# One program-ordered chain for all SP-queue DMAs, with delayed stores, moved weight fetches and FFN weight preparation spread over the attention phase

A Trainium2 kernel in Tile, reviewed for correctness before it was run.

## The reference

~~~python
import numpy as np
import jax
import jax.numpy as jnp
def _softmax(x, axis=-1):
    return jax.nn.softmax(x, axis=axis)
def _gelu(x):
    return jax.nn.gelu(x, approximate=True)
def _silu(x):
    return jax.nn.silu(x)
def _sigmoid(x):
    return jax.nn.sigmoid(x)
def _layernorm(x, axis=-1, eps=1e-05):
    m = jnp.mean(x, axis=axis, keepdims=True)
    v = jnp.var(x, axis=axis, keepdims=True)
    return (x - m) / jnp.sqrt(v + eps)
def _scatter_add(tgt, idx, src, axis=0):
    return tgt.at[idx].add(src)
def _segment_sum(src, seg, n):
    return jax.ops.segment_sum(src, seg, n)
kernel_name = 'mk_sandwich_d1_jaxref_r8_cf1b76'
def setup_inputs(seed: int=0):
    np.random.seed(seed)
    _w = jnp.asarray
    def _L0_attn_setup():
        import jax, jax.numpy as jnp
        import numpy as np
        BATCH, SEQ, D_MODEL, N_HEADS, D_HEAD = (2, 256, 256, 16, 128)
        ATTN_SCALE = np.sqrt(D_HEAD).astype(np.float32)
        IGNORE = jnp.float32(-100000.0)
        key = jax.random.key(seed)
        ks = jax.random.split(key, 5)
        init = 1.0 / np.sqrt(D_MODEL)
        return {'x': jax.random.normal(ks[0], (BATCH, SEQ, D_MODEL), jnp.float32), 'W_Q': jax.random.normal(ks[1], (N_HEADS, D_MODEL, D_HEAD), jnp.float32) * init, 'W_K': jax.random.normal(ks[2], (N_HEADS, D_MODEL, D_HEAD), jnp.float32) * init, 'W_V': jax.random.normal(ks[3], (N_HEADS, D_MODEL, D_HEAD), jnp.float32) * init, 'W_O': jax.random.normal(ks[4], (N_HEADS, D_HEAD, D_MODEL), jnp.float32) * init, 'b_Q': jnp.zeros((N_HEADS, D_HEAD), jnp.float32), 'b_K': jnp.zeros((N_HEADS, D_HEAD), jnp.float32), 'b_V': jnp.zeros((N_HEADS, D_HEAD), jnp.float32), 'b_O': jnp.zeros((D_MODEL,), jnp.float32)}
    _L0_attn_in = _L0_attn_setup()
    def _L0_ffn_setup():
        import jax, jax.numpy as jnp
        import numpy as np
        BLOCK_SIZE = 32
        HIDDEN_SIZE = 256
        MLP_DIM = 2048
        NVFP4_LUT = jnp.array([0.0, 0.5, 1.0, 1.5, 2.0, 3.0, 4.0, 6.0, 0.0, -0.5, -1.0, -1.5, -2.0, -3.0, -4.0, -6.0], dtype=jnp.float32)
        def dequant_nvfp4(W_packed, scales, block=BLOCK_SIZE):
            N = W_packed.shape[0]
            low = W_packed & 15
            high = W_packed >> 4 & 15
            idx = jnp.stack([low, high], axis=-1).reshape(N, -1)
            vals = NVFP4_LUT[idx]
            K = vals.shape[1]
            vals = vals.reshape(N, K // block, block) * scales[:, :, None]
            return vals.reshape(N, K)
        key = jax.random.key(seed)
        ks = jax.random.split(key, 7)
        x = jax.random.normal(ks[0], (4, 32, HIDDEN_SIZE), dtype=jnp.float32)
        gate_W_packed = jax.random.randint(ks[1], (MLP_DIM, HIDDEN_SIZE // 2), 0, 32, dtype=jnp.int32)
        gate_scales = jax.random.uniform(ks[2], (MLP_DIM, HIDDEN_SIZE // BLOCK_SIZE), dtype=jnp.float32) * 0.1 + 0.001
        up_W_packed = jax.random.randint(ks[3], (MLP_DIM, HIDDEN_SIZE // 2), 0, 32, dtype=jnp.int32)
        up_scales = jax.random.uniform(ks[4], (MLP_DIM, HIDDEN_SIZE // BLOCK_SIZE), dtype=jnp.float32) * 0.1 + 0.001
        down_W_packed = jax.random.randint(ks[5], (HIDDEN_SIZE, MLP_DIM // 2), 0, 32, dtype=jnp.int32)
        down_scales = jax.random.uniform(ks[6], (HIDDEN_SIZE, MLP_DIM // BLOCK_SIZE), dtype=jnp.float32) * 0.1 + 0.001
        return {'x': x, 'gate_W_packed': gate_W_packed, 'gate_scales': gate_scales, 'up_W_packed': up_W_packed, 'up_scales': up_scales, 'down_W_packed': down_W_packed, 'down_scales': down_scales}
    _L0_ffn_in = _L0_ffn_setup()
    _d = {'L0_attn_x': _L0_attn_in['x'], 'L0_attn_W_Q': _L0_attn_in['W_Q'], 'L0_attn_W_K': _L0_attn_in['W_K'], 'L0_attn_W_V': _L0_attn_in['W_V'], 'L0_attn_W_O': _L0_attn_in['W_O'], 'L0_attn_b_Q': _L0_attn_in['b_Q'], 'L0_attn_b_K': _L0_attn_in['b_K'], 'L0_attn_b_V': _L0_attn_in['b_V'], 'L0_attn_b_O': _L0_attn_in['b_O'], 'L0_ffn_gate_W_packed': _L0_ffn_in['gate_W_packed'], 'L0_ffn_gate_scales': _L0_ffn_in['gate_scales'], 'L0_ffn_up_W_packed': _L0_ffn_in['up_W_packed'], 'L0_ffn_up_scales': _L0_ffn_in['up_scales'], 'L0_ffn_down_W_packed': _L0_ffn_in['down_W_packed'], 'L0_ffn_down_scales': _L0_ffn_in['down_scales']}
    _x0 = _d['L0_attn_x']
    _d['L0_attn_x'] = jax.random.normal(jax.random.fold_in(jax.random.key(seed), 1), (16, 256, 256), dtype=_x0.dtype)
    del _x0
    return _d
def reference(L0_attn_x, L0_attn_W_Q, L0_attn_W_K, L0_attn_W_V, L0_attn_W_O, L0_attn_b_Q, L0_attn_b_K, L0_attn_b_V, L0_attn_b_O, L0_ffn_gate_W_packed, L0_ffn_gate_scales, L0_ffn_up_W_packed, L0_ffn_up_scales, L0_ffn_down_W_packed, L0_ffn_down_scales):
    def _L0_attn_ref(x, W_Q, W_K, W_V, W_O, b_Q, b_K, b_V, b_O):
        import jax, jax.numpy as jnp
        import numpy as np
        BATCH, SEQ, D_MODEL, N_HEADS, D_HEAD = (2, 256, 256, 16, 128)
        ATTN_SCALE = np.sqrt(D_HEAD).astype(np.float32)
        IGNORE = jnp.float32(-100000.0)
        q = jnp.einsum('bpd,hde->bphe', x, W_Q) + b_Q
        k = jnp.einsum('bpd,hde->bphe', x, W_K) + b_K
        v = jnp.einsum('bpd,hde->bphe', x, W_V) + b_V
        scores = jnp.einsum('bqhe,bkhe->bhqk', q, k) / ATTN_SCALE
        S = x.shape[1]
        causal = jnp.tril(jnp.ones((S, S), bool))
        scores = jnp.where(causal, scores, IGNORE)
        attn = jax.nn.softmax(scores, axis=-1)
        z = jnp.einsum('bkhe,bhqk->bqhe', v, attn)
        out = jnp.einsum('bqhe,hed->bqd', z, W_O) + b_O
        return out
    def _L0_ffn_ref(x, gate_W_packed, gate_scales, up_W_packed, up_scales, down_W_packed, down_scales):
        import jax, jax.numpy as jnp
        import numpy as np
        BLOCK_SIZE = 32
        HIDDEN_SIZE = 256
        MLP_DIM = 2048
        NVFP4_LUT = jnp.array([0.0, 0.5, 1.0, 1.5, 2.0, 3.0, 4.0, 6.0, 0.0, -0.5, -1.0, -1.5, -2.0, -3.0, -4.0, -6.0], dtype=jnp.float32)
        def dequant_nvfp4(W_packed, scales, block=BLOCK_SIZE):
            N = W_packed.shape[0]
            low = W_packed & 15
            high = W_packed >> 4 & 15
            idx = jnp.stack([low, high], axis=-1).reshape(N, -1)
            vals = NVFP4_LUT[idx]
            K = vals.shape[1]
            vals = vals.reshape(N, K // block, block) * scales[:, :, None]
            return vals.reshape(N, K)
        B, S, H = x.shape
        xt = x.reshape(B * S, H)
        Wg = dequant_nvfp4(gate_W_packed, gate_scales)
        Wu = dequant_nvfp4(up_W_packed, up_scales)
        Wd = dequant_nvfp4(down_W_packed, down_scales)
        gate = jnp.einsum('th,nh->tn', xt, Wg)
        up = jnp.einsum('th,nh->tn', xt, Wu)
        gelu = jnp.tanh(0.7978845608028654 * (gate + 0.044715 * gate ** 3)) * gate * 0.5 + gate * 0.5
        inter = gelu * up
        out = jnp.einsum('tn,hn->th', inter, Wd)
        return out.reshape(B, S, H)
    x = L0_attn_x
    x = x + _layernorm(_L0_attn_ref(_layernorm(x, axis=-1), L0_attn_W_Q, L0_attn_W_K, L0_attn_W_V, L0_attn_W_O, L0_attn_b_Q, L0_attn_b_K, L0_attn_b_V, L0_attn_b_O), axis=-1)
    x = x + _layernorm(_L0_ffn_ref(_layernorm(x, axis=-1), L0_ffn_gate_W_packed, L0_ffn_gate_scales, L0_ffn_up_W_packed, L0_ffn_up_scales, L0_ffn_down_W_packed, L0_ffn_down_scales), axis=-1)
    return x
_drawn_inputs = setup_inputs
def setup_inputs(seed=0):
    import zlib
    import numpy as np
    out = dict(_drawn_inputs(seed))
    spreads = {'L0_attn_b_Q': (0.0, 0.1),
     'L0_attn_b_K': (0.0, 0.1),
     'L0_attn_b_V': (0.0, 0.1),
     'L0_attn_b_O': (0.0, 0.1)}
    factors = {}
    for name, (base, spread) in spreads.items():
        noise = np.random.default_rng([zlib.crc32(name.encode()), seed]).standard_normal(out[name].shape)
        drawn = base * np.exp(spread * noise) if base else spread * noise
        out[name] = jnp.asarray(drawn.astype(out[name].dtype))
    for name, factor in factors.items():
        out[name] = (out[name] * factor).astype(out[name].dtype)
    return out
~~~

## The kernel before

This version passed the check below.

~~~python
import math
from collections import deque
from contextlib import ExitStack
import concourse.bass as bass
import concourse.tile as tile
from concourse import mybir
from concourse._compat import with_exitstack
from concourse.masks import make_identity
F32 = mybir.dt.float32
F32R = mybir.dt.float32r
I32 = mybir.dt.int32
AF = mybir.ActivationFunctionType
ALU = mybir.AluOpType
B, S, D, H, E, FF = 16, 256, 256, 16, 128, 2048
P = 128
NT = B * S
TB = 512
NBLK = NT // TB
NG = 8
BIG = 1.0e30
EPS = 1e-5
@with_exitstack
def kernel_body(
    ctx: ExitStack,
    tc: tile.TileContext,
    x: bass.AP,
    wq: bass.AP,
    wk: bass.AP,
    wv: bass.AP,
    wo: bass.AP,
    bq: bass.AP,
    bk: bass.AP,
    bv: bass.AP,
    bo: bass.AP,
    gp: bass.AP,
    gs: bass.AP,
    up: bass.AP,
    us: bass.AP,
    dp: bass.AP,
    ds: bass.AP,
    out: bass.AP,
):
    nc = tc.nc
    qscale = -1.0 / math.sqrt(E)
    const = ctx.enter_context(tc.tile_pool(name="const", bufs=1))
    wp = ctx.enter_context(tc.tile_pool(name="w", bufs=2))
    work = ctx.enter_context(tc.tile_pool(name="work", bufs=2))
    small = ctx.enter_context(tc.tile_pool(name="small", bufs=3))
    dram = ctx.enter_context(tc.tile_pool(name="dram", bufs=1, space=bass.MemoryType.DRAM))
    ps = ctx.enter_context(tc.tile_pool(name="ps", bufs=1, space=bass.MemoryType.PSUM))
    def f(ap):
        return ap.bitcast(F32)
    ident = const.tile([P, P], F32, name="ident")
    make_identity(nc, ident)
    mask = const.tile([P, 2 * P], F32, name="mask")
    nc.gpsimd.memset(mask, 0.0)
    nc.gpsimd.affine_select(
        out=mask[:, P:], in_=mask[:, P:], pattern=[[-1, P]],
        compare_op=ALU.is_ge, fill=BIG, base=0, channel_multiplier=1,
    )
    mhalf = const.tile([P, 4], F32, name="mhalf")
    nc.gpsimd.memset(mhalf, -0.5)
    bqk = const.tile([P, 3, H], F32, name="bqk")
    bqs = const.tile([P, H], F32, name="bqs")
    bob = const.tile([P, D], F32, name="bob")
    x1d = dram.tile([NT, D], F32, name="x1d")
    XT = {}
    ready = set()
    urgent, idle = deque(), deque()
    turn = [0]
    marks = {}
    lag = [0]
    def front(ins):
        marks.setdefault(ins.ins.engine, deque(maxlen=2)).append(ins.ins)
    def step(jobs):
        while jobs:
            with ExitStack() as behind:
                for m in marks.values():
                    behind.enter_context(tc.issue_after(m[lag[0]]))
                try:
                    next(jobs[0])
                    return
                except StopIteration:
                    jobs.popleft()
    def tick(every=2, often=1):
        turn[0] += 1
        for _ in range(often):
            step(urgent)
        if turn[0] % every == 0:
            step(idle)
    def finish(jobs):
        while jobs:
            step(jobs)
    def await_(found, key):
        while key not in found:
            step(urgent if urgent else idle)
    def half(t, b, hf):
        r = b * TB + hf * S
        return t[r : r + S, :].rearrange("(t p) d -> p t d", p=P)
    pow_ins = []
    def ln_stats(srcs):
        n = len(srcs)
        st = small.tile([P, 4, 6], F32, tag="st", name="st")
        mv = small.tile([P, 4, 2], F32, tag="mv", name="mv")
        rs = small.tile([P, 4], F32, tag="rs", name="rs")
        for t in range(n):
            nc.vector.bn_stats(st[:, t, :], srcs[t])
        for t in range(n):
            nc.vector.bn_aggr(mv[:, t, :], st[:, t, :])
        nc.vector.tensor_scalar(rs[:, :n], mv[:, :n, 1], EPS, None, ALU.add)
        pow_ins[:] = [nc.gpsimd.tensor_tensor(rs[:, :n], rs[:, :n], mhalf[:, :n], ALU.pow)]
        return mv, rs
    def pairs_of_h(ap, out):
        return ap.rearrange("p (two h) -> p two h" if out else "p (h two) -> p two h", two=2)
    def ln_apply(dst, src, mv, rs, t):
        return nc.vector.tensor_scalar(dst, src, mv[:, t, 0:1], rs[:, t : t + 1], ALU.subtract, ALU.mult)
    def ln_shift(mv, rs, n):
        nb = small.tile([P, 4], F32, tag="nb", name="nb")
        nc.vector.scalar_tensor_tensor(nb[:, :n], mv[:, :n, 0], -1.0, rs[:, :n], ALU.mult, ALU.mult)
        return nb
    def ln_apply_act(dst, src, nb, rs, t):
        nc.scalar.activation(dst, src, AF.Identity, bias=nb[:, t : t + 1], scale=rs[:, t : t + 1])
    def x_load(src, b, hf):
        xs = work.tile([P, 2, D], F32, tag="xs", name="xs", bufs=4)
        nc.sync.dma_start(xs, half(src, b, hf))
        return xs
    def wide(name):
        return work.tile([P, 4, D], F32, tag="wide", name=name, bufs=4)
    def spread(hop, tr):
        to = hop.rearrange("(k j) a n -> a j k n", k=4)
        for a in range(4):
            nc.sync.dma_start(to[a], tr[32 * a : 32 * (a + 1)])
    def turn_tokens(hop, xn):
        tr = wide("xtr").rearrange("p a b -> p (a b)").rearrange("p (k m i) -> p k m i", k=4, m=8)
        for kt in range(2):
            nc.vector.transpose(
                tr[:, :, 4 * kt : 4 * kt + 4, :].rearrange("p k t i -> p t k i"),
                xn[:, :, kt * P : (kt + 1) * P].rearrange("p t (k j) -> p t k j", k=4),
            )
            yield
        spread(hop, tr.rearrange("p k m i -> p k (m i)"))
        yield
    def split_tokens(key, hop):
        xr = wide("xr")
        nc.sync.dma_start(xr, hop)
        xr = xr.rearrange("p a (m i) -> p m a i", m=8)
        for _ in range(5):
            yield
        xt = work.tile([P, 2, 2, TB], F32R, tag="xT", name="xT", bufs=4)
        for kt in range(2):
            src = xr[:, 4 * kt : 4 * kt + 4]
            hi, lo = (xt[:, h, kt, :].rearrange("p (t a i) -> p t a i", t=4, a=4) for h in range(2))
            nc.scalar.copy(hi, src)
            yield
            nc.gpsimd.tensor_tensor(lo, src, f(hi), ALU.subtract)
            yield
        XT[key] = xt
        ready.add(key)
    def ln1(b):
        xs = [x_load(x, b, hf) for hf in range(2)]
        yield
        yield
        mv, rs = ln_stats([xs[hf][:, t, :] for hf in range(2) for t in range(2)])
        yield
        yield
        yield
        xn = wide("xn")
        for t in range(4):
            ln_apply(xn[:, t, :], xs[t // 2][:, t % 2, :], mv, rs, t)
            yield
        hop = dram.tile([P, 4, 2 * P], F32, tag="xhop", name="xhop", bufs=2)
        yield from turn_tokens(hop, xn)
        yield from split_tokens((1, b), hop)
    def to_xT(b, hf, xn, tag):
        tp = ps.tile([P, 2, S], F32, tag=tag, name="tpx")
        for kt in range(2):
            for t in range(2):
                nc.tensor.transpose(
                    tp[:, kt, t * P : (t + 1) * P], xn[:, t, kt * P : (kt + 1) * P], ident
                )
        if hf == 0:
            XT[1, b] = work.tile([P, 2, 2, TB], F32R, tag="xT", name="xT", bufs=4)
        cols = slice(hf * S, (hf + 1) * S)
        hi, lo = XT[1, b][:, 0, :, cols], XT[1, b][:, 1, :, cols]
        nc.scalar.copy(hi, tp)
        return nc.vector.tensor_tensor(lo, tp, f(hi), ALU.subtract)
    def ln1_now(b):
        xs = [x_load(x, b, hf) for hf in range(2)]
        yield
        mvrs = [ln_stats([xs[hf][:, t, :] for t in range(2)]) for hf in range(2)]
        front(pow_ins[0])
        xn = wide("xn")
        for hf in range(2):
            for t in range(2):
                front(ln_apply(xn[:, 2 * hf + t, :], xs[hf][:, t, :], *mvrs[hf], t))
        w_split(0, "k")
        for hf in range(2):
            front(to_xT(b, hf, xn[:, 2 * hf : 2 * hf + 2, :], ("pk", "pq")[hf]))
        ready.add((1, b))
    W = {}
    RAW = {}
    WD = {}
    def w_raw(g, n):
        src = {"q": wq, "k": wk, "v": wv, "o": wo}[n]
        raw = work.tile([P, 512], F32, tag="raw", name=f"raw{n}", bufs=5)
        nc.sync.dma_start(raw, src[g])
        RAW[g, n] = raw
    def w_tile(n):
        return wp.tile([P, 2, 512], F32R, tag=f"w{n}", name=f"w{n}", bufs=2)
    def w_split(p, n):
        raw = RAW.pop((p, n))
        w = w_tile(n)
        c = qscale if n == "q" else 1.0
        nc.scalar.activation(w[:, 0], raw, AF.Copy, scale=c)
        if n in "vo":
            nc.gpsimd.tensor_tensor(w[:, 1], raw, f(w[:, 0]), ALU.subtract)
        else:
            nc.vector.scalar_tensor_tensor(w[:, 1], raw, c, f(w[:, 0]), ALU.mult, ALU.subtract)
        WD[p, n] = dram.tile([P, 2, 512], F32, name=f"w{n}{p}")
        nc.sync.dma_start(WD[p, n], f(w))
        if p + 1 < NG:
            w_raw(p + 1, n)
        W[p, n] = w.rearrange("p s (k c) -> p s k c", k=2)
    def split(p, n):
        w_split(p, n)
        yield
    def w_get(p, n):
        if p < NG:
            urgent.append(split(p, n))
        elif p < len(pairs):
            w = w_tile(n)
            nc.sync.dma_start(f(w), WD[p % NG, n])
            W[p, n] = w.rearrange("p s (k c) -> p s k c", k=2)
    MOVING_LAST = ((0, 0), (1, 0), (0, 1))
    STATIONARY_LAST = ((0, 0), (0, 1), (1, 0))
    def mm3(o, terms, passes=STATIONARY_LAST, start=True, stop=True, shared=False):
        todo = [(lhs(a), rhs(c)) for lhs, rhs in terms for a, c in passes]
        for i, (lhs, rhs) in enumerate(todo):
            nc.tensor.matmul(
                o, lhs, rhs, start=start and i == 0, stop=stop and i == len(todo) - 1, skip_group_check=shared
            )
    units = [(b, g, j) for b in range(NBLK) for g in range(NG) for j in range(2)]
    N = len(units)
    pairs = [(b, g) for b in range(NBLK) for g in range(NG)]
    Q, K, V, PR, PT, PH, Z, PO = {}, {}, {}, {}, {}, {}, {}, {}
    def st_qk(i):
        b, g, j = units[i]
        h = 2 * g + j
        await_(ready, (1, b))
        await_(W, (i // 2, "k"))
        await_(W, (i // 2, "q"))
        xt = XT[1, b]
        wk_, wq_ = W[i // 2, "k"], W[i // 2, "q"]
        cols = slice(j * E, (j + 1) * E)
        pk = ps.tile([P, TB], F32, tag="pk", name="pk")
        mm3(pk, [(lambda a, kt=kt: wk_[:, a, kt, cols], lambda c, kt=kt: xt[:, c, kt, :]) for kt in range(2)], MOVING_LAST)
        kh = work.tile([P, TB], F32R, tag="kh", name="kh")
        kl = work.tile([P, TB], F32R, tag="kl", name="kl")
        kr = work.tile([P, 2, P], F32, tag="kr", name="kr")
        bias = bqk[:, 1, h : h + 1]
        nc.scalar.activation(kh, pk, AF.Identity, bias=bias)
        nc.scalar.activation(kr, pk.rearrange("p (a c) -> p a c", a=2)[:, :, 0:P], AF.Identity, bias=bias)
        nc.vector.scalar_tensor_tensor(kl, pk, bias, f(kh), ALU.add, ALU.subtract)
        K[i] = (kh, kl, kr)
        pq = ps.tile([P, TB], F32, tag="pq", name="pq")
        mm3(pq, [(lambda a, kt=kt: wq_[:, a, kt, cols], lambda c, kt=kt: xt[:, c, kt, :]) for kt in range(2)], MOVING_LAST)
        qh = work.tile([P, 2, P], F32R, tag="qh", name="qh")
        ql = work.tile([P, 2, P], F32R, tag="ql", name="ql")
        qr = work.tile([P, 2, P], F32, tag="qr", name="qr")
        bias = bqs[:, h : h + 1]
        pq2 = pq.rearrange("p (a c) -> p a c", a=2)
        nc.scalar.activation(qh, pq2[:, :, P:], AF.Identity, bias=bias)
        front(nc.scalar.activation(qr, pq2[:, :, 0:P], AF.Identity, bias=bias))
        front(nc.vector.scalar_tensor_tensor(ql, pq2[:, :, P:], bias, f(qh), ALU.add, ALU.subtract))
        Q[i] = (qh, ql, qr)
    def st_v(p, hf):
        await_(W, (p, "v"))
        xt, w = XT[1, pairs[p][0]], W[p, "v"]
        pv = ps.tile([P, 2, 2 * E], F32, tag="pv", name="pv")
        for bi in range(2):
            tok = slice(bi * S + hf * P, bi * S + hf * P + P)
            mm3(pv[:, bi, :], [(lambda a, kt=kt: xt[:, a, kt, tok], lambda c, kt=kt: w[:, c, kt, :]) for kt in range(2)])
        if hf == 0:
            vh = work.tile([P, 2, 2 * E], F32R, tag="vh", name="vh")
            vl = work.tile([P, 2, 2 * E], F32R, tag="vl", name="vl")
            front(nc.scalar.copy(vh, pv))
            front(nc.vector.tensor_tensor(vl, pv, f(vh), ALU.subtract))
            V[p] = [vh, vl, None]
        else:
            vr = work.tile([P, 2, 2 * E], F32, tag="vr", name="vr")
            front(nc.scalar.copy(vr, pv))
            V[p][2] = vr
    def st_s(u):
        qh, ql, qr = Q.pop(u)
        kh, kl, kr = K.pop(u)
        pr = work.tile([P, 3, 2, P], F32, tag="pr", name="pr")
        mn = small.tile([P, 2, 2], F32, tag="mn", name="mn")
        sm = small.tile([P, 2, 2], F32, tag="sm", name="sm")
        rc = small.tile([P, 2, 2], F32, tag="rc", name="rc")
        for bi in range(2):
            sc = ps.tile([P, 3 * P], F32, tag="sc", name="sc", bufs=2)
            ks = slice(bi * S, (bi + 1) * S)
            nc.tensor.matmul(sc[:, 0:P], qr[:, bi, :], kr[:, bi, :], start=True, stop=True)
            mm3(sc[:, P:], [(lambda a: (qh, ql)[a][:, bi, :], lambda c: (kh, kl)[c][:, ks])])
            for q, cs in ((0, slice(0, P)), (1, slice(P, 3 * P))):
                nc.vector.tensor_tensor_reduce(
                    sc[:, cs], sc[:, cs], mask[:, 2 * P - (cs.stop - cs.start) :], scale=1.0, scalar=3.0e38,
                    op0=ALU.add, op1=ALU.min, accum_out=mn[:, bi, q : q + 1],
                )
            scb = sc.rearrange("p (a c) -> p a c", a=3)
            parts = ((0, slice(0, 1)), (1, slice(1, 3)))
            for q, cs in parts:
                front(
                    nc.scalar.activation(
                        pr[:, cs, bi, :], scb[:, cs, :], AF.Exp, bias=mn[:, bi, q : q + 1], scale=-1.0,
                        accum_out=sm[:, bi, q : q + 1],
                    )
                )
            front(nc.vector.reciprocal(rc[:, bi, :], sm[:, bi, :]))
            for q, cs in parts:
                nc.gpsimd.tensor_scalar(
                    pr[:, cs, bi, :], pr[:, cs, bi, :], rc[:, bi, q : q + 1], 1.0, ALU.mult, ALU.mult
                )
        PR[u] = pr
    def st_t(u):
        pr = PR.pop(u)
        tr = work.tile([P, 4, 6, 32], F32, tag="tr", name="tr")
        front(
            nc.vector.transpose(
                tr.rearrange("p k m i -> p m k i"), pr.rearrange("p c b (k j) -> p (c b) k j", k=4)
            )
        )
        hop = dram.tile([P, 4, 6 * 32], F32, tag="hop", name="hop", bufs=3)
        spread(hop, tr.rearrange("p k m i -> p k (m i)"))
        pt = work.tile([P, 4, 6, 32], F32, tag="pt", name="pt")
        nc.sync.dma_start(pt.rearrange("p a m i -> p a (m i)"), hop)
        PT[u] = pt
    def st_p(u):
        pt = PT.pop(u).rearrange("p a m i -> p m a i")
        ph = work.tile([P, 2, 2, P], F32R, tag="ph", name="ph")
        pl = work.tile([P, 2, 2, P], F32R, tag="pl", name="pl")
        pd = work.tile([P, 2, P], F32, tag="pd", name="pd")
        four = [t.rearrange("p c b (a i) -> p (c b) a i", a=4) for t in (ph, pl)]
        front(nc.scalar.copy(four[0], pt[:, 0:4]))
        nc.gpsimd.tensor_tensor(four[1], pt[:, 0:4], f(four[0]), ALU.subtract)
        front(nc.scalar.copy(pd.rearrange("p b (a i) -> p b a i", a=4), pt[:, 4:6]))
        PH[u] = (ph, pl, pd)
    def st_z(u):
        b, g, j = units[u]
        ph, pl, pd = PH.pop(u)
        vh, vl, vr = V[u // 2]
        e = slice(j * E, (j + 1) * E)
        pz = ps.tile([P, TB], F32, tag="pz", name="pz")
        for bi in range(2):
            o = pz[:, bi * S : (bi + 1) * S]
            mm3(o, [(lambda a: (vh, vl)[a][:, bi, e], lambda c: (ph, pl)[c][:, :, bi, :])], MOVING_LAST, stop=False)
            nc.tensor.matmul(o[:, P:], vr[:, bi, e], pd[:, bi, :], start=False, stop=True)
        zh = work.tile([P, TB], F32R, tag="zh", name="zh", bufs=3)
        zl = work.tile([P, TB], F32R, tag="zl", name="zl", bufs=3)
        bias = bqk[:, 2, 2 * g + j : 2 * g + j + 1]
        front(nc.scalar.activation(zh, pz, AF.Identity, bias=bias))
        front(nc.vector.scalar_tensor_tensor(zl, pz, bias, f(zh), ALU.add, ALU.subtract))
        Z[u] = (zh, zl)
    def st_o(p, half):
        b, g = pairs[p]
        await_(W, (p, "o"))
        w = W[p, "o"]
        z = [Z[2 * p + j] for j in range(2)]
        if g == 0:
            PO[b, half] = ps.tile([P, 2, D], F32, tag=f"po{half}", name="po")
        po = PO[b, half]
        for t in range(2):
            tok = slice((2 * half + t) * P, (2 * half + t + 1) * P)
            mm3(
                po[:, t, :], [(lambda a, j=j: z[j][a][:, tok], lambda c, j=j: w[:, c, j, :]) for j in range(2)],
                start=g == 0 and t == 0, stop=g == NG - 1, shared=True,
            )
        if g == NG - 1:
            if half == 0:
                PO[b] = wide("att")
            a = PO[b][:, 2 * half : 2 * half + 2, :]
            front(nc.vector.tensor_tensor(a, po, bob.unsqueeze(1).to_broadcast([P, 2, D]), ALU.add))
            if half == 1:
                urgent.append(mid(b, PO.pop(b)))
    HOP2 = {}
    def mid(b, att):
        a = [att[:, t, :] for t in range(4)]
        xs = [x_load(x, b, hf) for hf in range(2)]
        xt = [xs[t // 2][:, t % 2, :] for t in range(4)]
        mv, rs = ln_stats(a)
        yield
        yield
        for t in range(4):
            ln_apply(a[t], a[t], mv, rs, t)
            yield
            if t % 2:
                hf = t // 2
                nc.gpsimd.tensor_tensor(xs[hf], xs[hf], att[:, 2 * hf : 2 * hf + 2, :], ALU.add)
                nc.sync.dma_start(half(x1d, b, hf), xs[hf])
                yield
        mv, rs = ln_stats(xt)
        yield
        yield
        xn = wide("xn")
        for t in range(4):
            ln_apply(pairs_of_h(xn[:, t, :], True), pairs_of_h(xt[t], False), mv, rs, t)
            yield
        HOP2[b] = dram.tile([P, 4, 2 * P], F32, name=f"xhop{b}")
        yield from turn_tokens(HOP2[b], xn)
        ready.add((0, b))
    FW = {}
    FD = {}
    FSRC = {"g": (gp, gs), "u": (up, us), "d": (dp, ds)}
    def f_tile(n):
        return wp.tile([P, 2, 2, 256], F32R, tag=f"f{n}", name=f"w{n}", bufs=2)
    def f_make(g, n):
        psrc, ssrc = FSRC[n]
        def temp(dtype, name):
            return work.tile([P, 2, 256], dtype, tag="raw", name=name, bufs=5)
        ld = temp(F32, "ld")
        pk, sc = ld[:, 0, :].bitcast(I32), ld[:, 1, :]
        nc.sync.dma_start(pk, psrc[g])
        nc.sync.dma_start(sc, ssrc[g].unsqueeze(1).to_broadcast([8, 16, 256]))
        yield
        yield
        c, sg, t, v = temp(I32, "codes"), temp(F32, "sg"), temp(F32, "t"), temp(F32, "v")
        nc.vector.tensor_scalar(c[:, 0, :], pk, 15, None, ALU.bitwise_and)
        nc.vector.tensor_scalar(c[:, 1, :], pk, 4, 15, ALU.arith_shift_right, ALU.bitwise_and)
        nc.vector.tensor_scalar(sg, c, 8.0, -2.0, ALU.is_ge, ALU.mult)
        yield
        nc.vector.tensor_scalar(c, c, 7, None, ALU.bitwise_and)
        nc.vector.tensor_scalar(t, c, 4.0, 0.5, ALU.max, ALU.mult)
        yield
        nc.vector.scalar_tensor_tensor(v, c, 0.5, t, ALU.mult, ALU.add)
        nc.vector.tensor_scalar(t, c, 6.0, 8.0, ALU.max, ALU.subtract)
        nc.gpsimd.tensor_tensor(v, v, t, ALU.add)
        yield
        yield
        nc.vector.scalar_tensor_tensor(v, sg, 1.0, v, ALU.add, ALU.mult)
        nc.gpsimd.tensor_tensor(v, v, sc.unsqueeze(1).to_broadcast([P, 2, 256]), ALU.mult)
        yield
        yield
        w = f_tile(n)
        nc.scalar.copy(w[:, 0], v)
        nc.gpsimd.tensor_tensor(w[:, 1], v, f(w[:, 0]), ALU.subtract)
        FD[g, n] = dram.tile([P, 2, 2, 256], F32, name=f"f{n}{g}")
        nc.sync.dma_start(FD[g, n], f(w))
        FW[0, g, n] = w
        yield
    def f_get(sb, g, n):
        if sb == 0:
            idle.append(f_make(g, n))
        elif sb < NBLK // 2:
            w = f_tile(n)
            nc.sync.dma_start(f(w), FD[g, n])
            FW[sb, g, n] = w
    I = {}
    def st_gu(q, c):
        sb, g, bb = parts[q]
        b = 2 * sb + bb
        await_(ready, (2, b))
        for n in "gu":
            await_(FW, (sb, g, n))
        xt = XT[2, b]
        wg, wu = FW[sb, g, "g"], FW[sb, g, "u"]
        cols = slice(c * P, (c + 1) * P)
        pg = ps.tile([P, TB], F32, tag=("pk", "pq")[c], name="pg")
        mm3(pg, [(lambda a, kt=kt: wg[:, a, kt, cols], lambda s, kt=kt: xt[:, s, kt, :]) for kt in range(2)], MOVING_LAST)
        pu = ps.tile([P, TB], F32, tag="sc", name="pu", bufs=2)
        mm3(pu, [(lambda a, kt=kt: wu[:, a, kt, cols], lambda s, kt=kt: xt[:, s, kt, :]) for kt in range(2)], MOVING_LAST)
        ge = work.tile([P, TB], F32, tag="kh", name="ge")
        nc.scalar.activation(ge, pg, AF.Gelu_apprx_tanh)
        it = work.tile([P, TB], F32, tag="kl", name="it")
        nc.vector.tensor_tensor(it, pu, ge, ALU.mult)
        th, tl, bufs = (("zh", "zl", 3), ("ph", "pl", 2))[c]
        ih = work.tile([P, TB], F32R, tag=th, name="ih", bufs=bufs)
        il = work.tile([P, TB], F32R, tag=tl, name="il", bufs=bufs)
        front(nc.scalar.copy(ih, it))
        front(nc.vector.tensor_tensor(il, it, f(ih), ALU.subtract))
        I[q, c] = (ih, il)
    ACC = {}
    X1 = {}
    def st_d(q, halves, cs=(0, 1)):
        sb, g, bb = parts[q]
        b = 2 * sb + bb
        await_(FW, (sb, g, "d"))
        w = FW[sb, g, "d"]
        i = [I[q, c] for c in range(2)]
        for c in cs if len(cs) == 1 else ((0, 1),):
            c = (c,) if isinstance(c, int) else c
            for half in halves:
                if g == 0 and 0 in c:
                    ACC[b, half] = ps.tile([P, 2, D], F32, tag=(("po0", "po1"), ("pv", "pz"))[bb][half], name="pd")
                po = ACC[b, half]
                for t in range(2):
                    n = 2 * half + t
                    tok = slice(n * P, (n + 1) * P)
                    mm3(
                        po[:, t, :], [(lambda a, k=k: i[k][a][:, tok], lambda s, k=k: w[:, s, k, :]) for k in c],
                        start=g == 0 and t == 0 and 0 in c, stop=g == NG - 1 and 1 in c, shared=True,
                    )
                if g == NG - 1 and 1 in c:
                    a = work.tile([P, 2, D], F32, tag="fa", name="fa")
                    front(nc.vector.tensor_copy(a, po))
                    urgent.append(end(b, half, a))
    def end(b, half, a):
        r = b * TB + half * S
        xs = X1[b][half]
        mv, rs = ln_stats([a[:, t, :] for t in range(2)])
        yield
        yield
        nb = ln_shift(mv, rs, 2)
        for t in range(2):
            ln_apply_act(a[:, t, :], a[:, t, :], nb, rs, t)
        (nc.vector if b == NBLK - 1 else nc.gpsimd).tensor_tensor(xs, xs, a, ALU.add)
        nc.sync.dma_start(out[r : r + S, :].rearrange("(t p) d -> p t d", p=P), xs)
        yield
    def scale_bias():
        nc.gpsimd.tensor_scalar(bqs, bqk[:, 0, :], qscale, 1.0, ALU.mult, ALU.mult)
        yield
    first = ln1_now(0)
    next(first)
    for n in "kqvo":
        w_raw(0, n)
    nc.sync.dma_start(bqk[:, 0, :], bq)
    nc.sync.dma_start(bqk[:, 1, :], bk)
    nc.sync.dma_start(bqk[:, 2, :], bv)
    nc.sync.dma_start(bob, bo.unsqueeze(0).to_broadcast([P, D]))
    warm = ps.tile([P, 4, P], F32, tag="pz", name="warm")
    for n in range(24):
        nc.tensor.transpose(warm[:, n % 4, :], ident, ident)
    urgent.append(first)
    finish(urgent)
    urgent.append(scale_bias())
    for n in "qv":
        urgent.append(split(0, n))
    finish(urgent)
    for n in "kq":
        w_get(1, n)
    w_get(0, "o")
    w_get(1, "v")
    for i in range(-3, N + 1):
        p = i // 2
        odd = i % 2 == 1
        if p >= 0:
            if not odd and p < len(pairs):
                b, g = pairs[p]
                if g == 1 and b + 1 < NBLK:
                    urgent.append(ln1(b + 1))
                if b == NBLK - 1 and 1 <= g < 4:
                    f_get(0, 0, "gud"[g - 1])
                if b == NBLK - 1 and 4 <= g < 6:
                    urgent.append(split_tokens((2, g - 4), HOP2[g - 4]))
                for n in "kqv":
                    w_get(p + 2, n)
            if odd:
                w_get(p + 1, "o")
        if 0 <= i + 2 < N:
            st_s(i + 2)
            tick()
        fills = [None, None]
        if not odd and p - 1 >= 0:
            fills = [lambda hf=hf: st_o(p - 1, hf) for hf in range(2)]
        if odd and 0 <= p + 1 < len(pairs):
            fills = [lambda hf=hf: st_v(p + 1, hf) for hf in range(2)]
        if fills[0]:
            fills[0]()
            tick()
        if 0 <= i < N:
            st_z(i)
            tick()
        if i + 3 < N:
            st_qk(i + 3)
            tick()
            tick()
        if fills[1]:
            fills[1]()
            tick()
        if 0 <= i + 2 < N:
            st_t(i + 2)
        if 0 <= i + 1 < N:
            st_p(i + 1)
            tick()
    parts = [(sb, g, bb) for sb in range(NBLK // 2) for g in range(NG) for bb in range(2)]
    lag[0] = -1
    for q in range(len(parts) + 1):
        stages = []
        if q < len(parts):
            sb, g, bb = parts[q]
            if bb == 0:
                if g + 1 < NG:
                    for n in "gud":
                        f_get(sb, g + 1, n)
                else:
                    for n in "gud":
                        f_get(sb + 1, 0, n)
            if g == 3 and sb + 1 < NBLK // 2:
                b = 2 * sb + 2 + bb
                await_(ready, (0, b))
                urgent.append(split_tokens((2, b), HOP2[b]))
            if g == NG - 2:
                b = 2 * sb + bb
                X1[b] = [x_load(x1d, b, hf) for hf in range(2)]
            stages.extend((st_gu, (q, c)) for c in range(2))
        if 0 < q < len(parts):
            stages.extend((st_d, (q - 1, (hf,))) for hf in range(2))
            stages = [stages[n] for n in (0, 2, 1, 3)]
        elif q > 0:
            stages.extend((st_d, (q - 1, (0, 1), (c,))) for c in range(2))
        for st, args in stages:
            st(*args)
            tick(1, 2 if q < 2 or q >= len(parts) - 2 else 1)
    finish(urgent)
_OUTS = [((NT, D), "float32")]
def kernel(**inputs):
    import numpy as np
    import concourse.bacc as bacc
    from concourse.bass_utils import run_bass_kernel_spmd
    a = {n.removeprefix("L0_"): np.asarray(v) for n, v in inputs.items()}
    def heads(w):
        return w.reshape(NG, 2, 2, P, E).transpose(0, 3, 2, 1, 4).reshape(NG, P, 512)
    def rows(w):
        return w.reshape(NG, P, 2, P).transpose(0, 3, 2, 1).reshape(NG, P, 256)
    def row_scales(s):
        return s.reshape(NG, P, 2, 8).transpose(0, 3, 2, 1).reshape(NG, 8, 256)
    laid = {
        "x": a["attn_x"].reshape(NT, D),
        "wq": heads(a["attn_W_Q"]),
        "wk": heads(a["attn_W_K"]),
        "wv": heads(a["attn_W_V"]),
        "wo": a["attn_W_O"].reshape(NG, 2, E, D).transpose(0, 2, 1, 3).reshape(NG, P, 512),
        "bq": a["attn_b_Q"].T,
        "bk": a["attn_b_K"].T,
        "bv": a["attn_b_V"].T,
        "bo": a["attn_b_O"],
        "gp": rows(a["ffn_gate_W_packed"]),
        "gs": row_scales(a["ffn_gate_scales"]),
        "up": rows(a["ffn_up_W_packed"]),
        "us": row_scales(a["ffn_up_scales"]),
        "dp": a["ffn_down_W_packed"].reshape(D, NG, P).transpose(1, 2, 0),
        "ds": a["ffn_down_scales"].reshape(D, NG, 8).transpose(1, 2, 0),
    }
    nc = bacc.Bacc("TRN2", target_bir_lowering=False, num_devices=1, dynamic_dma_scratch_size=1024)
    arrays, args = {}, []
    for name, v in laid.items():
        v = np.ascontiguousarray(v)
        arrays[f"in_{name}"] = v
        args.append(nc.dram_tensor(f"in_{name}", v.shape, mybir.dt.from_np(v.dtype), kind="ExternalInput").ap())
    for i, (shape, dtype) in enumerate(_OUTS):
        dt = mybir.dt.from_np(np.dtype(dtype))
        args.append(nc.dram_tensor(f"out_{i}", shape, dt, kind="ExternalOutput").ap())
    with tile.TileContext(nc) as tc:
        kernel_body(tc, *args)
    r = run_bass_kernel_spmd(nc, [arrays], core_ids=[0])
    return r.results[0]["out_0"].reshape(B, S, D)
~~~

## The change

The kernel issues all its DMAs from SP. This version passes each through `dma()`, which places it behind the previous one with `tc.issue_after`, so the queue follows code order. To keep the head of that queue from stalling, stores are written some steps after their data is produced, and loads are requested only after the last reader of the slot they will take. FFN weight dequantisation becomes a long idle job starting in block 1, and every FFN pass then reloads the finished weights from DRAM.

~~~diff
--- before.py
+++ after.py
@@ -65,8 +65,15 @@
     bob = const.tile([P, D], F32, name="bob")
     x1d = dram.tile([NT, D], F32, name="x1d")
     XT = {}
     ready = set()
+    queue = [None]
+    def dma(dst, src):
+        if queue[0] is None:
+            queue[0] = nc.sync.dma_start(dst, src).ins
+            return
+        with tc.issue_after(queue[0]):
+            queue[0] = nc.sync.dma_start(dst, src).ins
     urgent, idle = deque(), deque()
     turn = [0]
     marks = {}
     lag = [0]
@@ -81,10 +88,16 @@
                     next(jobs[0])
                     return
                 except StopIteration:
                     jobs.popleft()
+    late = deque()
+    def overdue(now):
+        while late and late[0][0] <= now:
+            _, do, args = late.popleft()
+            do(*args)
     def tick(every=2, often=1):
         turn[0] += 1
+        overdue(turn[0])
         for _ in range(often):
             step(urgent)
         if turn[0] % every == 0:
             step(idle)
@@ -121,31 +134,34 @@
     def ln_apply_act(dst, src, nb, rs, t):
         nc.scalar.activation(dst, src, AF.Identity, bias=nb[:, t : t + 1], scale=rs[:, t : t + 1])
     def x_load(src, b, hf):
         xs = work.tile([P, 2, D], F32, tag="xs", name="xs", bufs=4)
-        nc.sync.dma_start(xs, half(src, b, hf))
+        dma(xs, half(src, b, hf))
         return xs
     def wide(name):
         return work.tile([P, 4, D], F32, tag="wide", name=name, bufs=4)
     def spread(hop, tr):
         to = hop.rearrange("(k j) a n -> a j k n", k=4)
         for a in range(4):
-            nc.sync.dma_start(to[a], tr[32 * a : 32 * (a + 1)])
+            dma(to[a], tr[32 * a : 32 * (a + 1)])
     def turn_tokens(hop, xn):
         tr = wide("xtr").rearrange("p a b -> p (a b)").rearrange("p (k m i) -> p k m i", k=4, m=8)
         for kt in range(2):
             nc.vector.transpose(
                 tr[:, :, 4 * kt : 4 * kt + 4, :].rearrange("p k t i -> p t k i"),
                 xn[:, :, kt * P : (kt + 1) * P].rearrange("p t (k j) -> p t k j", k=4),
             )
             yield
+        for _ in range(6):
+            yield
         spread(hop, tr.rearrange("p k m i -> p k (m i)"))
-        yield
+        for _ in range(2):
+            yield
     def split_tokens(key, hop):
         xr = wide("xr")
-        nc.sync.dma_start(xr, hop)
+        dma(xr, hop)
         xr = xr.rearrange("p a (m i) -> p m a i", m=8)
-        for _ in range(5):
+        for _ in range(7):
             yield
         xt = work.tile([P, 2, 2, TB], F32R, tag="xT", name="xT", bufs=4)
         for kt in range(2):
             src = xr[:, 4 * kt : 4 * kt + 4]
@@ -202,9 +218,9 @@
     WD = {}
     def w_raw(g, n):
         src = {"q": wq, "k": wk, "v": wv, "o": wo}[n]
         raw = work.tile([P, 512], F32, tag="raw", name=f"raw{n}", bufs=5)
-        nc.sync.dma_start(raw, src[g])
+        dma(raw, src[g])
         RAW[g, n] = raw
     def w_tile(n):
         return wp.tile([P, 2, 512], F32R, tag=f"w{n}", name=f"w{n}", bufs=2)
     def w_split(p, n):
@@ -215,22 +231,25 @@
         if n in "vo":
             nc.gpsimd.tensor_tensor(w[:, 1], raw, f(w[:, 0]), ALU.subtract)
         else:
             nc.vector.scalar_tensor_tensor(w[:, 1], raw, c, f(w[:, 0]), ALU.mult, ALU.subtract)
-        WD[p, n] = dram.tile([P, 2, 512], F32, name=f"w{n}{p}")
-        nc.sync.dma_start(WD[p, n], f(w))
+        W[p, n] = w.rearrange("p s (k c) -> p s k c", k=2)
         if p + 1 < NG:
             w_raw(p + 1, n)
-        W[p, n] = w.rearrange("p s (k c) -> p s k c", k=2)
+        late.append((turn[0] + 6, w_keep, (p, n, w)))
+    def w_keep(p, n, w):
+        WD[p, n] = dram.tile([P, 2, 512], F32, name=f"w{n}{p}")
+        dma(WD[p, n], f(w))
     def split(p, n):
         w_split(p, n)
         yield
     def w_get(p, n):
         if p < NG:
             urgent.append(split(p, n))
         elif p < len(pairs):
+            overdue(turn[0] + 6)
             w = w_tile(n)
-            nc.sync.dma_start(f(w), WD[p % NG, n])
+            dma(f(w), WD[p % NG, n])
             W[p, n] = w.rearrange("p s (k c) -> p s k c", k=2)
     MOVING_LAST = ((0, 0), (1, 0), (0, 1))
     STATIONARY_LAST = ((0, 0), (0, 1), (1, 0))
     def mm3(o, terms, passes=STATIONARY_LAST, start=True, stop=True, shared=False):
@@ -332,9 +351,9 @@
         )
         hop = dram.tile([P, 4, 6 * 32], F32, tag="hop", name="hop", bufs=3)
         spread(hop, tr.rearrange("p k m i -> p k (m i)"))
         pt = work.tile([P, 4, 6, 32], F32, tag="pt", name="pt")
-        nc.sync.dma_start(pt.rearrange("p a m i -> p a (m i)"), hop)
+        dma(pt.rearrange("p a m i -> p a (m i)"), hop)
         PT[u] = pt
     def st_p(u):
         pt = PT.pop(u).rearrange("p a m i -> p m a i")
         ph = work.tile([P, 2, 2, P], F32R, tag="ph", name="ph")
@@ -395,17 +414,18 @@
             yield
             if t % 2:
                 hf = t // 2
                 nc.gpsimd.tensor_tensor(xs[hf], xs[hf], att[:, 2 * hf : 2 * hf + 2, :], ALU.add)
-                nc.sync.dma_start(half(x1d, b, hf), xs[hf])
                 yield
         mv, rs = ln_stats(xt)
         yield
         yield
         xn = wide("xn")
         for t in range(4):
             ln_apply(pairs_of_h(xn[:, t, :], True), pairs_of_h(xt[t], False), mv, rs, t)
             yield
+        for hf in range(2):
+            dma(half(x1d, b, hf), xs[hf])
         HOP2[b] = dram.tile([P, 4, 2 * P], F32, name=f"xhop{b}")
         yield from turn_tokens(HOP2[b], xn)
         ready.add((0, b))
     FW = {}
@@ -418,10 +438,10 @@
         def temp(dtype, name):
             return work.tile([P, 2, 256], dtype, tag="raw", name=name, bufs=5)
         ld = temp(F32, "ld")
         pk, sc = ld[:, 0, :].bitcast(I32), ld[:, 1, :]
-        nc.sync.dma_start(pk, psrc[g])
-        nc.sync.dma_start(sc, ssrc[g].unsqueeze(1).to_broadcast([8, 16, 256]))
+        dma(pk, psrc[g])
+        dma(sc, ssrc[g].unsqueeze(1).to_broadcast([8, 16, 256]))
         yield
         yield
         c, sg, t, v = temp(I32, "codes"), temp(F32, "sg"), temp(F32, "t"), temp(F32, "v")
         nc.vector.tensor_scalar(c[:, 0, :], pk, 15, None, ALU.bitwise_and)
@@ -442,18 +462,17 @@
         yield
         w = f_tile(n)
         nc.scalar.copy(w[:, 0], v)
         nc.gpsimd.tensor_tensor(w[:, 1], v, f(w[:, 0]), ALU.subtract)
+        for _ in range(3):
+            yield
         FD[g, n] = dram.tile([P, 2, 2, 256], F32, name=f"f{n}{g}")
-        nc.sync.dma_start(FD[g, n], f(w))
-        FW[0, g, n] = w
+        dma(FD[g, n], f(w))
         yield
     def f_get(sb, g, n):
-        if sb == 0:
-            idle.append(f_make(g, n))
-        elif sb < NBLK // 2:
+        if sb < NBLK // 2:
             w = f_tile(n)
-            nc.sync.dma_start(f(w), FD[g, n])
+            dma(f(w), FD[g, n])
             FW[sb, g, n] = w
     I = {}
     def st_gu(q, c):
         sb, g, bb = parts[q]
@@ -499,9 +518,9 @@
                         po[:, t, :], [(lambda a, k=k: i[k][a][:, tok], lambda s, k=k: w[:, s, k, :]) for k in c],
                         start=g == 0 and t == 0 and 0 in c, stop=g == NG - 1 and 1 in c, shared=True,
                     )
                 if g == NG - 1 and 1 in c:
-                    a = work.tile([P, 2, D], F32, tag="fa", name="fa")
+                    a = work.tile([P, 2, D], F32, tag="fa", name="fa", bufs=4)
                     front(nc.vector.tensor_copy(a, po))
                     urgent.append(end(b, half, a))
     def end(b, half, a):
         r = b * TB + half * S
@@ -512,21 +531,23 @@
         nb = ln_shift(mv, rs, 2)
         for t in range(2):
             ln_apply_act(a[:, t, :], a[:, t, :], nb, rs, t)
         (nc.vector if b == NBLK - 1 else nc.gpsimd).tensor_tensor(xs, xs, a, ALU.add)
-        nc.sync.dma_start(out[r : r + S, :].rearrange("(t p) d -> p t d", p=P), xs)
+        for _ in range(1 if b == NBLK - 1 else 4):
+            yield
+        dma(out[r : r + S, :].rearrange("(t p) d -> p t d", p=P), xs)
         yield
     def scale_bias():
         nc.gpsimd.tensor_scalar(bqs, bqk[:, 0, :], qscale, 1.0, ALU.mult, ALU.mult)
         yield
     first = ln1_now(0)
     next(first)
     for n in "kqvo":
         w_raw(0, n)
-    nc.sync.dma_start(bqk[:, 0, :], bq)
-    nc.sync.dma_start(bqk[:, 1, :], bk)
-    nc.sync.dma_start(bqk[:, 2, :], bv)
-    nc.sync.dma_start(bob, bo.unsqueeze(0).to_broadcast([P, D]))
+    dma(bqk[:, 0, :], bq)
+    dma(bqk[:, 1, :], bk)
+    dma(bqk[:, 2, :], bv)
+    dma(bob, bo.unsqueeze(0).to_broadcast([P, D]))
     warm = ps.tile([P, 4, P], F32, tag="pz", name="warm")
     for n in range(24):
         nc.tensor.transpose(warm[:, n % 4, :], ident, ident)
     urgent.append(first)
@@ -534,28 +555,20 @@
     urgent.append(scale_bias())
     for n in "qv":
         urgent.append(split(0, n))
     finish(urgent)
-    for n in "kq":
-        w_get(1, n)
-    w_get(0, "o")
-    w_get(1, "v")
     for i in range(-3, N + 1):
         p = i // 2
         odd = i % 2 == 1
         if p >= 0:
             if not odd and p < len(pairs):
                 b, g = pairs[p]
                 if g == 1 and b + 1 < NBLK:
                     urgent.append(ln1(b + 1))
-                if b == NBLK - 1 and 1 <= g < 4:
-                    f_get(0, 0, "gud"[g - 1])
+                if b == 1 and g == 0:
+                    idle.extend(f_make(fg, n) for fg in range(NG) for n in "gud")
                 if b == NBLK - 1 and 4 <= g < 6:
                     urgent.append(split_tokens((2, g - 4), HOP2[g - 4]))
-                for n in "kqv":
-                    w_get(p + 2, n)
-            if odd:
-                w_get(p + 1, "o")
         if 0 <= i + 2 < N:
             st_s(i + 2)
             tick()
         fills = [None, None]
@@ -577,24 +590,22 @@
             fills[1]()
             tick()
         if 0 <= i + 2 < N:
             st_t(i + 2)
+        for pn, n in ((p + 3, "k"), (p + 3, "q")) if odd else ((p + 2, "v"), (p + 1, "o")):
+            w_get(pn, n)
         if 0 <= i + 1 < N:
             st_p(i + 1)
             tick()
     parts = [(sb, g, bb) for sb in range(NBLK // 2) for g in range(NG) for bb in range(2)]
+    finish(idle)
+    for n in "gud":
+        f_get(0, 0, n)
     lag[0] = -1
     for q in range(len(parts) + 1):
         stages = []
         if q < len(parts):
             sb, g, bb = parts[q]
-            if bb == 0:
-                if g + 1 < NG:
-                    for n in "gud":
-                        f_get(sb, g + 1, n)
-                else:
-                    for n in "gud":
-                        f_get(sb + 1, 0, n)
             if g == 3 and sb + 1 < NBLK // 2:
                 b = 2 * sb + 2 + bb
                 await_(ready, (0, b))
                 urgent.append(split_tokens((2, b), HOP2[b]))
@@ -609,8 +620,11 @@
             stages.extend((st_d, (q - 1, (0, 1), (c,))) for c in range(2))
         for st, args in stages:
             st(*args)
             tick(1, 2 if q < 2 or q >= len(parts) - 2 else 1)
+        if q < len(parts) and bb == 0:
+            for n in "gud":
+                f_get(*((sb, g + 1) if g + 1 < NG else (sb + 1, 0)), n)
     finish(urgent)
 _OUTS = [((NT, D), "float32")]
 def kernel(**inputs):
     import numpy as np
~~~

## The check

The check is the build for the chip, then a run in the instruction-level simulator with its race detector on. The run must end, and the outputs must be finite and agree with the reference within bounds. The ways it can end:

A. it passes
B. a data race: two accesses to the same memory (SBUF, PSUM or DRAM) that nothing orders, a PSUM bank conflict among them
C. a semaphore race: a wait that different increments can meet, or an increment or clear that is not ordered with a wait and can change what the wait sees
D. deadlock or hang: instructions wait on each other for ever, whether the build finds the cycle, the simulator stops, or the run times out
E. NaN or inf turns up in an output or on the way
F. wrong values: finite, but they differ from the reference by more than the check allows
G. a read of memory that was never written or still holds another tile's data, or an access out of bounds
H. the build refuses the kernel: no space, an operand or instruction that the hardware rules do not allow, or a check of the builder such as low-precision accumulation
I. the chip stops the program with an error

## The review, before the run

The main risk is the chain: `with tc.issue_after(queue[0])` ties every DMA to the one coded before it. All these edges point backwards in code. A cycle therefore needs a tile whose first write is coded while all slots of its tag still have accessors coded later. A postponed store is such an accessor, so each DMA-related tag was counted in code order.

**wk/wq, 2 slots.** `w_get(p + 3, "k")` runs at i=2p+1, after `st_qk(2p+4)`. Pair p+1 finished at i=2p, so only p+2 and p+3 are live.

**wv/wo, 2 slots.** `w_get(p + 2, "v")` at i=2p follows `st_v(p)`, which was coded at i=2p-1. `w_get(p + 1, "o")` follows both halves of `st_o(p - 1)`. Two tiles are live in each case.

**Postponed `w_keep`.**
- It also reads the w tile, six ticks after the split.
- The k, q and v splits of pair 0 fall due at turn 6, the first tick of i=-1. `split(2,"k")` cannot be stepped before turn 11.
- The tightest case is "o", if `await_` made its split just before `st_o`. Five ticks follow, then `w_get`. The sixth tick calls `overdue` before `step(urgent)`, so the store still precedes the next split.
- For p >= NG, `overdue(turn[0] + 6)` empties `late` before the load. `WD[p % NG, n]` therefore exists.

**raw, 5 slots.** Each split consumes one tile and then loads one, so four are live. The last splits (pair 7) are queued by i=12, and `f_make` starts at i=16. `idle` runs one job at a time, and each job uses exactly five tiles.

**fg/fu/fd, 2 slots.** `f_make` jobs are sequential, and each stores `FD[g, n]` before the next tile of its tag. About 24×12=288 idle steps are needed and roughly 390 are available; `finish(idle)` covers any rest. In the FFN, `f_get` for g+1 now follows the stages. At q=2 the last read of `FW[0,0,"d"]`, in `st_d(1)`, is coded before the load of group 2. Issued at the top of the trip, three tiles would have been live.

**xs, 4 slots.** `mid` now holds two tiles until its late x1d stores. For block 7 those are coded at the 15th step: one step comes in the attention loop and 12 in q=0 and q=1, so the stores fall at q=2. X1 first takes slots at q=12. The four `end` jobs need about 28 steps from q=15 and finish near q=23; the next X1 loads are at q=28.

**fa.** Four ends can wait in the FIFO, and `bufs=4` matches. The tag has one allocation site.

**wide, xT, pt, hop.** At most three wide tiles are live. xT reaches four only with two FFN block pairs. pt(i+2) is loaded while only pt(i+1) is live. `hop` is a DRAM tile, declared with `bufs=3`.

**Keys for `await_`.** It would spin for ever on a missing key with both deques empty. k, q and v start at pair 1 and o at pair 0, from i=-3 and i=-2; pair 0's k, q and v are split beforehand. `FW[0,0,*]` is set before q=0, and group g+1 is set two trips before use. `(2, b)` for b >= 2 is queued at g==3 of the preceding super-block; `(2, 0)` and `(2, 1)` are queued in the attention loop, at g=4 and g=5 of block 7.

**Data ordering.** The chain edge is NoSync, so it does not prove that data has landed. The fourth `spread` store and `dma(pt..., hop)` are adjacent and have a true read-after-write. Tile must keep its tracked wait beside the added edge. The earlier version already had such pairs: a marked `tensor_copy(a, po)` followed by `end`'s `bn_stats` under `issue_after`.

**Space.** The sum is about 2.8 KiB const, 56 KiB w, 142 KiB work and 0.9 KiB small. That is near 202 KiB per partition, 4 KiB more than before. The Trainium skill's SBUF page gives about 208 KiB usable even with the default scratch.

**Values.** Arithmetic is unchanged. xs is not modified between its add and its delayed store. The FFN reload of already rounded float32r bits is the path that later super-blocks used before. PSUM tags are unchanged.

The place that deserves the least trust is the chain combined with the postponed `w_keep` stores, where a slip of a few ticks would close a slot cycle.

Chances: A 83%, B 4%, C 1%, D 7%, E 0.5%, F 1%, G 1%, H 2%, I 0.5%.

Forecast: A

## The result

The version passed the check. It also gave the right result on a Trainium2 chip.

## An earlier try

An earlier version of this change deadlocked:

~~~text
DeadlockException: Deadlock detected!
Tile fa_21029 (needed by I-21030, InstTensorCopy from kernel.py::520) is waiting for a slot of tag 'fa' (without tag= or offset=, a tile's tag is its name) of pool 'work' (bufs=2); all of that tag's slots are held by fa_20991, fa_21021.
If the tiles on a line above must be live at the same time, raise bufs= for their tag or give some of them another tag.
  line 663, in kernel: with tile.TileContext(nc) as tc:
~~~

From that version to this one:

~~~diff
--- before.py
+++ after.py
@@ -90,11 +90,13 @@
                 except StopIteration:
                     jobs.popleft()
     late = deque()
+    def overdue(now):
+        while late and late[0][0] <= now:
+            _, do, args = late.popleft()
+            do(*args)
     def tick(every=2, often=1):
         turn[0] += 1
-        while late and late[0][0] <= turn[0]:
-            _, do, args = late.popleft()
-            do(*args)
+        overdue(turn[0])
         for _ in range(often):
             step(urgent)
         if turn[0] % every == 0:
@@ -244,6 +246,7 @@
         if p < NG:
             urgent.append(split(p, n))
         elif p < len(pairs):
+            overdue(turn[0] + 6)
             w = w_tile(n)
             dma(f(w), WD[p % NG, n])
             W[p, n] = w.rearrange("p s (k c) -> p s k c", k=2)
@@ -516,7 +519,7 @@
                         start=g == 0 and t == 0 and 0 in c, stop=g == NG - 1 and 1 in c, shared=True,
                     )
                 if g == NG - 1 and 1 in c:
-                    a = work.tile([P, 2, D], F32, tag="fa", name="fa")
+                    a = work.tile([P, 2, D], F32, tag="fa", name="fa", bufs=4)
                     front(nc.vector.tensor_copy(a, po))
                     urgent.append(end(b, half, a))
     def end(b, half, a):
~~~

## Which parts matter

Each of these was run through the same check:

- the change without its part at lines 132 to 223 (from `nc.sync.dma_start(to[a], tr[32 * a : 32 * (a + 1)])`) of the kernel before: passed the check
- the change without its part at lines 422 to 503 (from `nc.sync.dma_start(pk, psrc[g])`) of the kernel before: deadlocked ("DeadlockException: Deadlock detected! / Tile fa_21509 (needed by I-21510, InstTensorCopy from kernel.py::524) is waiting for a slot of tag 'fa' (without tag= or offset=, a tile's tag is its name) of pool 'work' (bufs=2); all of that tag's slots are held by fa_21471, fa_21501. / If the tiles on a line above must be live at the same time, raise bufs= for their tag or give some of them another tag.")

## Why

**Where the runs decide: `fa`.** `end` now yields four more times before its store for every block but the last, so one `end` takes seven steps. The kernel before took three. Jobs in `urgent` run one after another, so the second `end` of a pair starts later, and its tile stays live longer.

Both failing runs had two `fa` slots. In the earlier try the names are 8 apart from `fa_21021` to `fa_21029`. That fits one copy, six matmuls and the next tile, if tiles and instructions share one counter, as `fa_21029` and `I-21030` suggest. Only q=64 handles both halves in one `st_d` call with a single `c`, so the three tiles are block 6 half 1, block 7 half 0 and block 7 half 1. The gap of 30 from `fa_20991` to `fa_21021` agrees. It holds one copy, 18 matmuls, one store, and the nine tiles and instructions of `ln_stats`.

In code order:
1. q=63: the copy into `fa_20991`.
2. q=64, first tick: the `ln_stats` of its `end`.
3. q=64, second stage: the copy into `fa_21021`, then the copy into `fa_21029`. The latter is the waiter.
4. The tick after that: the third step of `end(6, 1)`, with `fa_20991`'s last readers.

The waiter needs a slot that step 4 must free. Step 4 runs under `issue_after(m[lag[0]])` with `lag[0] = -1`. Its `ln_shift` on the Vector engine is therefore placed behind the newest `front` mark, which is the waiter itself. `nb` comes from that `ln_shift`, and `ln_apply_act` needs `nb` to read the tile. That closes the cycle. The edge belongs to `front` and `step`, not to the new DMA chain.

`work.tile([P, 2, D], F32, tag="fa", name="fa", bufs=4)` removes the wait. The second left-out run kept `overdue` and the longer `end` but restored two slots. It deadlocked with the same spacings, 30 and 8. It also restored the old `f_make` and `f_get`. The earlier try had the new ones, so neither `overdue` nor those edits alone cures or causes the stop. By count three tiles are live at the waiter, so three slots should do (not run).

In the kernel before, the three-step `end(6, 1)` reached its last reads in the first tick of q=64, ahead of both copies. Two slots were enough there.

**Postponed `w_keep`.** The store reads a w slot six ticks after its split. `overdue(turn[0])` runs before `step(urgent)`, so by count the store is coded before the split that reuses the slot. The first left-out run stored at once, outside the chain, with the old delays in `turn_tokens` and `split_tokens`, and with `spread`, the `xr` load and the raw weight loads off the chain too; it passed. The postponement is therefore not needed for a right result when the store is outside the chain, and the full version passed with it. A longer delay is not run. The earlier try lacked `overdue(turn[0] + 6)` and raised its error on leaving the `TileContext`, after the whole body had been traced, so every `WD` key existed without it. Whether that call is needed for anything else is not shown.

**FFN weight slots.** `f_get` for group g+1 follows the stages, after the last `st_d` on group g-1. At the top of the trip, the load at the head of the chain would wait for that `st_d`, whose inputs need no later DMA. By count that is a delay, not a cycle (not run). `finish(idle)` ensures that `FD[g, n]` exists before `f_get(0, 0, n)`.

**Chain and data.** The chain orders issue only. The race detector passed `spread` followed by `dma(pt..., hop)`, so the tracked wait survives beside the added edge.

**Not settled.** No run isolates the chain alone, the new `w_get` positions or the late `x1d` stores.

## On a chip

The Trainium skill's page "DMA: Bandwidth & Descriptors" says that two DMAs on one queue are not ordered by that queue and that only the full completion count shows that data has landed, so real timing could expose a missing wait in the many DRAM round trips. The result reported for this version on a Trainium2 chip was right; how often it was run there, and how fast, is not shown.

## The review in hindsight

The forecast was right. The step that mattered was the rule that a cycle needs a first write coded while all slots still have later accessors, applied tag by tag. It was applied to `fa` as well: "Four ends can wait in the FIFO, and `bufs=4` matches."

That line is too coarse. At the copy of the fourth tile, the first `end` has already made its last read of its tile, so three tiles are live. The review also did not say what would make two slots fatal: `front` on the copy, and `step` placing the next `end`'s `ln_shift` behind it.

The emphasis was misplaced too. It gave the least trust to "the chain combined with the postponed `w_keep` stores". The versions with and without the postponement passed, while the deadlocks shown lie in `fa`, whose copy is no DMA. Counting `end`'s yields (three steps before, seven after) against the ticks of trips 63 and 64 would have singled out `fa` from the code alone.

Its doubt whether a tracked wait survives beside a NoSync edge was fair, and the pass with the race detector on answers it for this kernel.

## What to carry to other kernels

When a job in a FIFO is given extra steps, recount how late the jobs behind it make their last reads, and compare that with the slots of every tile they hold; the last trip, with its different stage order, needs its own count. Look also for ordering edges that put a releasing read behind the very write that needs the slot: here a marked copy and `issue_after` turned two slots into a cycle. Issue order on one DMA queue is not completion order, so a store followed by a load of the same bytes still needs its own wait.
